# A change to a kernel

A Trainium2 kernel in raw Bass. Each change is traced through the code before it is run; then its result is given, and at the end why.

## The inputs

From the reference program:

~~~python
kernel_name = 'mk_cond_resid_d4_seqx_r4_0424c8'
~~~

The reference program's inputs, by name, type and shape:

~~~text
x: float32 [8, 512, 256]
itok_B_0_2: int32 [8]
itok_B_0_30: int32 [8]
itok_B_0_7: int32 [8]
condB_zX: float32 [8]
condB_zY: float32 [8]
condB_zR: float32 [8]
L0_cond_W1: float32 [256, 64]
L0_cond_b1: float32 [64]
L0_cond_v: float32 [64]
L1_cond_W: float32 [32, 256, 256]
L1_cond_b: float32 [32, 256]
L2_cond_wi: float32 [1024, 256]
L2_cond_wo: float32 [256, 1024]
L2_cond_common_wi_a: float32 [16, 256]
L2_cond_common_wi_b: float32 [1024, 16]
L2_cond_common_wo_a: float32 [16, 1024]
L2_cond_common_wo_b: float32 [256, 16]
L2_cond_experts_wi_a: float32 [8, 16, 256]
L2_cond_experts_wi_b: float32 [8, 1024, 16]
L2_cond_experts_wo_a: float32 [8, 16, 1024]
L2_cond_experts_wo_b: float32 [8, 256, 16]
~~~

## The kernel

This version passes the check below. Parts that the changes do not touch are left out, as marked.

~~~python
from contextlib import ExitStack
import concourse.bass as bass
from concourse import mybir
F32 = mybir.dt.float32
F32R = mybir.dt.float32r
BF16 = mybir.dt.bfloat16
I32 = mybir.dt.int32
ALU = mybir.AluOpType
ACT = mybir.ActivationFunctionType
ds = bass.ds
P = 128
B, S, D = 8, 512, 256
A = 64
F = 1024
C = D // P
J = S // P
KF = F // P
LORA_ALPHA = 2.0
RC = 16
ND = D + 2
NCAT, NEXP = 31, 8
XR = 4
Q = 32
NEG = -1e30
CF_ID, CF_TOK = 0, P
CF_LO, CF_SIGN = CF_TOK + J, CF_TOK + J + 2 + 1
CF_CLO, CF_CSIGN, CF_PICK = CF_SIGN + 3, CF_SIGN + 3 + B, CF_SIGN + 3 + 2 * B
CF_N = CF_PICK + J
CB_ID, CB_LO, CB_UP = 0, P, 2 * P
CB_MASK = 3 * P
CB_HOT = CB_MASK + 3 * J
CB_CSEL = CB_HOT + B
CB_N = CB_CSEL + P
GROUPS = [range(0, 2), range(2, B)]
EX = P + 1
WS = 4
EARLY = 6
ALPHA_N = D + F
BETA_N = F + D
def need(eng, sem, value):
    if isinstance(value, int) and value <= 0:
        return
    eng.wait_ge(sem, value)
def build(nc, xT_d, xn_d, cf_d, cb_d, typeq_d, types_d, ids_d, z_d, w1_d, b1v_d, wc_d, bc_d, wi_d, wo_d,
          la_common_d, la_expert_d, lb_common_d, lb_expert_d, out_d):
    with ExitStack() as ctx:
        def sb(name, shape, dt=F32):
            return ctx.enter_context(nc.sbuf_tensor(name, shape, dt))
        def bank(name):
            return ctx.enter_context(nc.psum_tensor(name, [P, S], F32))
        def sem(name):
            return ctx.enter_context(nc.semaphore(name))
        cf = sb("cf", [P, CF_N])
        cb = sb("cb", [P, CB_N], BF16)
# ... lines 55 to 59 left out
        rowc = sb("rowc", [P, 4])
# ... lines 61 to 73 left out
        diagterm = sb("diagterm", [P, 2, B, P], BF16)
        m3 = [sb(f"m3{g}", [P, S + J], BF16) for g in range(2)]
        scol = [sb(f"scol{g}", [P, J, 3 * Q]) for g in range(2)]
        e_in = sb("e_in", [P, 2, B, J])
        e_all = sb("e_all", [P, 2, B, J])
        zeros = sb("zeros", [P, S], BF16)
        lowest = sb("lowest", [P, 1])
        blockmax = sb("blockmax", [P, 2, J])
        maxcol = sb("maxcol", [P, 2, 1])
        maxtmp = sb("maxtmp", [P, J])
        coef = [sb(f"coef{g}", [P, S], F32R) for g in range(2)]
        e4_hi = sb("e4_hi", [P, J * EX], F32R)
        e4_lo = sb("e4_lo", [P, J * EX], F32R)
# ... lines 87 to 118 left out
        hid_lo = sb("hid_lo", [P, 2, S], F32R)
        x3 = sb("x3", [P, C, S])
        x3_next = sb("x3_next", [P, C, S])
        xT = scratch[:, :].rearrange("p (r c s) -> p r c s", r=XR, c=C)
        t_lin, t_quad, t_y, t_out = (xT[:, i] for i in range(4))
        rowbuf = [x2[:, :, :, :].rearrange("p a c s -> p (a c) s"), scratch[:, 0:4 * S].rearrange("p (a s) -> p a s", a=4)]
        negmax = sb("negmax", [3 * Q, S + J])
        rest = sb("rest", [3 * Q, S + J])
        mid = sb("mid", [3 * Q, S + J], BF16)
        xb = [bank("xb0"), bank("xb1")]
        tb_ = ctx.enter_context(nc.psum_tensor("tb", [P, C, S], F32))
        ob = ctx.enter_context(nc.psum_tensor("ob", [P, C, S], F32))
        rb = [bank("rb0"), bank("rb1")]
        names = """ld_cf ld_cb ld_types ld_z ld_w1 ld_wi ld_wo ld_common ld_xn ld_wc ld_lora ld_ids
        proj_mm score_mm turned tanh_done scol_done sel_done m3_done srow_used
        spread_mm e_in_done e_done coef_raw_done coef_hi_done coef_done
        carry_mm logit_mm num_mm turn_mm l1_mm fold_mm hid_mm out_mm
        h_hi_done exp_done c_hi_done x1_hi_done x2_done x2_hi_done hid_hi_done w_hi_done lin_done wc_hi_done
        h_lo_done e4_hi_done e4_lo_done c_done p_hi_done p_lo_done x1_done x1_lo_done x2_lo_done hid_lo_done w_sum_done
        x3_done quad_done out_done dve_step den_step prod_done
        zeros_done warm_zero end_out end_x3 end_lin end_y end_stored e4_zero ones_done lora_hi_done lora_done wc_res_done wc_lo_done w_lo_done srow_step pick_started mid_done mid_placed row_types y_done near_done shifted diag_step diag_done types_done stored""".split()
        s = {n: sem(n) for n in names}
        end_shifted = [sem(f"end_shifted{c}") for c in range(C)]
        ld_xT = [sem(f"ld_xT{i}") for i in range(XR)]
        block = ctx.enter_context(nc.Block())
        FOLDS = [("wi", 0, 0), ("wi", 1, 0), ("wo", 0), ("wo", 1), ("wi", 0, 1), ("wi", 1, 1), ("wo", 2), ("wo", 3)]
        NFOLD = len(FOLDS)
        fold_at = {f: i for i, f in enumerate(FOLDS)}
        LORA = [(slice(0, D), slice(0, F)), (slice(D, D + F), slice(F, F + D))]
        def group(n):
            return 0 if isinstance(n, int) and n in GROUPS[0] else 1
        def score_bank(g):
            return ob[:, 1, :] if g else tb_[:, 0, :]
        def spread(e4):
            return e4[:, :].rearrange("p (j x) -> p j x", x=EX)[:, :, 0:P:J]
        def wfold(f, part):
            if f[0] == "wi":
                return {"raw": wi, "hi": wi_hi, "lo": wi_lo}[part][:, f[1], f[2] * S:(f[2] + 1) * S]
            return {"raw": wo, "hi": wo_hi, "lo": wo_lo}[part][:, 2 * f[1]:2 * f[1] + 2, :].rearrange("p k d -> p (k d)")
        def near_features(eng, b):
            eng.wait_ge(s["shifted"], 4 * 16 * (b + 1))
            for c in range(C):
                eng.tensor_tensor(x3_next[:, c, :], x3_next[:, c, :], x3[:, 1 - c, :], ALU.add).then_inc(s["near_done"], 1)
        def product(eng, b):
            eng.wait_ge(s["lin_done"], b + 1)
            eng.tensor_tensor(t_lin, t_lin, x3[:, :, :], ALU.mult).then_inc(s["prod_done"], 1)
        @block.sync
        def _(sp):
            def load_xT(b):
                if b >= XR:
                    sp.wait_ge(s["proj_mm"], b - XR + 1)
                sp.dma_start(xT[:, b % XR], xT_d[b]).then_inc(ld_xT[b % XR], 16)
            def load_xn(n, slot):
                if not (isinstance(n, int) and n < 2):
                    sp.wait_ge(s["h_hi_done"], n)
                    sp.wait_ge(s["x1_done"], J * (n - 1))
                sp.dma_start(xn[:, ds(slot, 1)], xn_d[ds(n, 1)].rearrange("b p j d -> p b j d")).then_inc(s["ld_xn"], 16)
            def load_wc(n, slot):
                cat = sp.value_load(ids[0:1, ds(n, 1)], min_val=0, max_val=NCAT)
                need(sp, s["x2_done"], C * (n - 1))
                need(sp, s["wc_lo_done"], n)
                sp.dma_start(wc_raw[:, :, :], wc_d[ds(cat, 1)].rearrange("e p c d -> (e p) c d")).then_inc(s["ld_wc"], 16)
                sp.dma_start(bc[:, ds(slot, 1)], bc_d[ds(cat, 1)].rearrange("e p c -> p e c")).then_inc(s["ld_wc"], 16)
            def load_lora(n):
                expert = sp.value_load(ids[0:1, ds(n + B, 1)], min_val=0, max_val=NEXP - 1)
                need(sp, s["lora_done"], 4 * n)
                for raw, expert_d in ((la_raw, la_expert_d), (lb_raw, lb_expert_d)):
                    sp.dma_start(raw[4 * RC:, :], expert_d[ds(expert, 1)].rearrange("e r n -> (e r) n")).then_inc(s["ld_lora"], 16)
# ... lines 187 to 212 left out
            def shifts(half):
                return (((slice(1, P), slice(0, P - 1)), (slice(0, 1), slice(0, 1))) if half == 0 else
                        ((slice(0, P - 1), slice(1, P)), (slice(P - 1, P), slice(P - 1, P))))
            def shift(b):
                sp.wait_ge(s["x3_done"], b + 1)
                for half in range(C):
                    for to, at in shifts(half):
                        sp.dma_start(x3_next[to, half, :], x3[at, 1 - half, :]).then_inc(s["shifted"], 16)
            def store(n):
                sp.wait_ge(s["out_done"], n + 1)
                sp.dma_start(out_d[ds(n, 1)].rearrange("b p c s -> (b p) c s"), t_out).then_inc(s["stored"], 16)
            def step(b, l3=True, xn_left=True):
                slot = b & 1
                load_lora(b + 1)
                if l3:
                    shift(b - 1)
                load_wc(b + 1, 1 - slot)
                if xn_left:
                    load_xn(b + 2, slot)
                if l3:
                    store(b - 1)
# ... lines 234 to 249 left out
        def _(pe):
            def split_matmul(out, w_hi, w_lo, x_hi, x_lo, first, last):
                pe.matmul(out, w_hi, x_hi, start=first, stop=False)
                pe.matmul(out, w_hi, x_lo, start=False, stop=False)
                return pe.matmul(out, w_lo, x_hi, start=False, stop=last)
            def project(b):
                pe.wait_ge(ld_xT[b % XR], 16 * (b // XR + 1))
                if b >= 2:
                    pe.wait_ge(s["scol_done"], b - 1)
                for c in range(C):
                    mm = pe.matmul(rb[b % 2][0:A, :], w1[:, c, :], xT[:, b % XR, c, :], start=c == 0, stop=c == C - 1)
                mm.then_inc(s["proj_mm"], 1)
            def score(b):
                pe.wait_ge(s["tanh_done"], b + 1)
                for j in range(J):
                    mm = pe.matmul(rb[b % 2][:, j:j + 1], tanhT[:, b % 2, j * P:(j + 1) * P], b1v[:, 1:2],
                                   start=True, stop=True)
                mm.then_inc(s["score_mm"], 1)
            def score_rows(g):
                pe.wait_ge(s["scol_done"], GROUPS[g].stop)
                for j in range(J):
                    mm = pe.transpose(score_bank(g)[0:3 * Q, j * P:(j + 1) * P], scol[g][:, j, :], cf[:, CF_ID:CF_ID + P])
                mm.then_inc(s["turned"], 1)
            def spread_maxima(g):
                pe.wait_ge(s["m3_done"], g + 1)
                pe.wait_ge(s["mid_placed"], g + 1)
                if g:
                    pe.wait_ge(s["x2_done"], C * 2)
                else:
                    pe.wait_ge(s["sel_done"], 1)
                blocks = m3[g][:, S:S + J]
                for b in GROUPS[g]:
                    pe.matmul(xb[1][:, b * J:(b + 1) * J], sel[:, b, :], blocks, start=True, stop=True)
                pe.matmul(xb[1][:, B * J:(B + 1) * J], cb[:, CB_CSEL:CB_CSEL + P], blocks, start=True, stop=True)
                pe.matmul(xb[0][:, :], cb[:, CB_CSEL:CB_CSEL + P], m3[g][:, 0:S], start=True, stop=True)\
                    .then_inc(s["spread_mm"], 1)
            def carry_sums(n):
                need(pe, s["x2_done"], C * n)
                if isinstance(n, int) and n == 0:
                    pe.wait_ge(s["ones_done"], 2)
                if isinstance(n, int) and n in (0, 2):
                    pe.wait_ge(s["coef_raw_done"], group(n) + 1)
                pe.wait_ge(s["e4_lo_done"], n + 1)
                pe.wait_ge(s["h_hi_done"], n + 1)
                pe.wait_ge(s["h_lo_done"], n + 1)
                for j in range(J):
                    cols = slice(j * P, (j + 1) * P)
                    mm = split_matmul(xb[0][:, 0:ND], e4_hi[:, cols], e4_lo[:, cols], h_hi[:, j, :], h_lo[:, j, :],
                                      j == 0, j == J - 1)
                mm.then_inc(s["carry_mm"], 1)
            def logits(n):
                need(pe, s["x2_done"], C * n)
                if isinstance(n, int) and n in (0, 2):
                    pe.wait_ge(s["e_in_done"], group(n) + 1)
                if isinstance(n, int) and n == 0:
                    pe.wait_ge(s["diag_done"], 1)
                pe.matmul(xb[1][:, :], sel[:, ds(n, 1), :].rearrange("p o m -> p (o m)"), m3[group(n)][:, 0:S],
                          start=True, stop=False)
                pe.matmul(xb[1][:, :], cb[:, CB_ID:CB_ID + P], diagmask[:, ds(n, 1), :].broadcast_to([P, J, P]),
                          start=False, stop=True).then_inc(s["logit_mm"], 1)
            def pool_block(n, j):
                if j == 0:
# ... lines 312 to 323 left out
            def turn(n, j):
                pe.wait_ge(s["x1_done"], J * n + j + 1)
                if j == 0:
                    pe.wait_ge(s["w_sum_done"], 2 if isinstance(n, int) and n == 0 else NFOLD * n + NFOLD // 2)
                for c in range(C):
                    mm = pe.transpose(tb_[:, c, j * P:(j + 1) * P], x1n[:, j, c * P:(c + 1) * P], cf[:, CF_ID:CF_ID + P])
                mm.then_inc(s["turn_mm"], 1)
            def layer1(n):
                pe.wait_ge(s["x1_hi_done"], n + 1)
                pe.wait_ge(s["x1_lo_done"], n + 1)
                pe.wait_ge(s["wc_hi_done"], n + 1)
                pe.wait_ge(s["wc_lo_done"], n + 1)
                for co in range(C):
                    for c in range(C):
                        cols = slice(co * P, (co + 1) * P)
                        mm = split_matmul(xb[co][:, :], wc_hi[:, c, cols], wc_lo[:, c, cols], x1_hi[:, c, :], x1_lo[:, c, :],
                                          c == 0, c == C - 1)
                    mm.then_inc(s["l1_mm"], 1)
            def fold(n, f):
                i = fold_at[f]
                if i in (0, 2):
                    pe.wait_ge(s["lora_done"], 4 * n + i + 2)
                first = isinstance(n, int) and n == 0
                if i in ((2, 3) if first else (NFOLD // 2, NFOLD // 2 + 1)):
                    pe.wait_ge(s["x1_lo_done"], n + 1)
                elif first and i < 2:
                    pe.wait_ge(s["srow_used"], 1)
                else:
                    pe.wait_ge(s["w_sum_done"], NFOLD * n + i - 1)
                if f[0] == "wi":
                    mm = pe.matmul(tb_[:, i % 2, :], la[:, f[1] * P:(f[1] + 1) * P], lb[:, f[2] * S:(f[2] + 1) * S],
                                   start=True, stop=True)
                else:
                    for k in range(2):
                        kf = 2 * f[1] + k
                        mm = pe.matmul(tb_[:, i % 2, k * D:(k + 1) * D], la[:, D + kf * P:D + (kf + 1) * P], lb[:, F:F + D],
                                       start=True, stop=True)
                mm.then_inc(s["fold_mm"], 1)
# ... lines 362 to 377 left out
            def output(b, k):
# ... lines 379 to 388 left out
                for c in range(C):
# ... lines 390 to 392 left out
                    if c == 0 and k == KF - 1 and isinstance(b, int) and b == B - 1:
                        mm.then_inc(s["end_out"], 1)
                mm.then_inc(s["out_mm"], 1)
            def keep_warm(count):
                for _ in range(count):
                    pe.matmul(ob[:, 0, :], zeros[:, 0:P], zeros[:, :], start=True, stop=True)
            pe.wait_ge(s["warm_zero"], 1)
            keep_warm(8)
            pe.wait_ge(s["ld_w1"], 32)
# ... lines 402 to 405 left out
            pe.wait_ge(s["ld_cf"], 16)
            score_rows(0)
            project(2)
            project(3)
            score(2)
            score(3)
            project(4)
            keep_warm(4)
            spread_maxima(0)
            project(5)
            carry_sums(0)
            logits(0)
            score(4)
            fold(0, FOLDS[0])
            fold(0, FOLDS[1])
            pool_block(0, 0)
            pool_block(0, 1)
            score(5)
            pool_block(0, 2)
# ... lines 425 to 494 left out
        def _(act):
            def split_h(n):
                act.wait_ge(s["ld_xn"], 16 * (n + 1))
                need(act, s["num_mm"], J * n)
                act.activation(h_hi[:, :, 0:D], xn[:, ds(n & 1, 1)].rearrange("p o j d -> p (o j) d"),
                               ACT.Copy).then_inc(s["h_hi_done"], 1)
            def exps(n):
                act.wait_ge(s["logit_mm"], n + 1)
                need(act, s["p_lo_done"], n)
                for l in range(J):
                    act.activation(p_raw[:, 0, l * P:(l + 1) * P], xb[1][:, l * P:(l + 1) * P], ACT.Exp,
                                   bias=scol[group(n)][:, l, ds(n, 1)]).then_inc(s["exp_done"], 1)
            def round_carry(n):
                act.wait_ge(s["carry_mm"], n + 1)
                need(act, s["num_mm"], J * n)
                act.activation(cs[:, :], xb[0][:, 0:ND], ACT.Copy,
                               scale=cf[:, ds(n + CF_CSIGN, 1)]).then_inc(s["c_hi_done"], 1)
            def spread_exps(g):
                act.wait_ge(s["e_in_done"], g + 1)
                bs = GROUPS[g]
                act.activation(e_all[:, g, bs.start:bs.stop], e_in[:, g, bs.start:bs.stop], ACT.Exp).then_inc(s["e_done"], 1)
                act.activation(p_raw[:, 1, :], xb[0][:, :], ACT.Exp, bias=maxcol[:, g]).then_inc(s["coef_raw_done"], 1)
            def round_coef(g):
                act.wait_ge(s["coef_raw_done"], g + 1)
                act.activation(coef[g][:, :], p_raw[:, 1, :], ACT.Copy,
                               scale=cf[:, CF_SIGN + 2:CF_SIGN + 3]).then_inc(s["coef_hi_done"], 1)
            def start_pick(g):
                act.wait_ge(s["row_types"], 1)
                act.wait_ge(s["srow_step"], 2 * g + 1)
                if g:
                    act.wait_ge(s["m3_done"], g)
                act.activation(negmax[:, 0:S], rowbuf[g][0:3 * Q, 0, :], ACT.Copy,
                               scale=rowc[0:3 * Q, 0:1]).then_inc(s["pick_started"], 1)
            def place_mid(g):
                act.wait_ge(s["mid_done"], g + 1)
                act.activation(m3[g][Q:2 * Q, :], mid[Q:2 * Q, :], ACT.Copy).then_inc(s["mid_placed"], 1)
            def split_x1(n):
                act.wait_ge(s["turn_mm"], J * (n + 1))
                need(act, s["l1_mm"], C * n)
                act.activation(x1_hi[:, :, :], tb_[:, :, :], ACT.Copy).then_inc(s["x1_hi_done"], 1)
            def bias_x2(n):
                need(act, s["x3_done"], n - 1)
                for c in range(C):
                    act.wait_ge(s["l1_mm"], C * n + c + 1)
                    act.activation(x2[:, ds(n & 1, 1), c, :].rearrange("p o s -> p (o s)"), xb[c][:, :], ACT.Identity,
                                   bias=bc[:, ds(n & 1, 1), c]).then_inc(s["x2_done"], 1)
            def split_wc(n):
                act.wait_ge(s["wc_res_done"], 2 * (n + 1))
                need(act, s["l1_mm"], C * n)
                act.activation(wc_hi[:, :, :], wc_raw[:, :, :], ACT.Copy).then_inc(s["wc_hi_done"], 1)
            def round_lora(n, g):
                if g == 0:
                    act.wait_ge(s["ld_lora"], 2 * 16 * (n + 1))
                need(act, s["fold_mm"], NFOLD * n - 2 + 2 * g)
                for i, cols in enumerate(LORA[g]):
                    part, raw = ((la, la_raw), (lb, lb_raw))[i]
                    act.activation(part[:, cols], raw[:, cols], ACT.Copy,
                                   scale=cf[:, CF_SIGN + i:CF_SIGN + i + 1]).then_inc(s["lora_hi_done"], 1)
            def relu_hidden(b, k):
                act.wait_ge(s["hid_mm"], KF * b + k + 1)
                need(act, s["out_mm"], KF * b + k - 1)
                act.activation(hid_hi[:, k % 2, :], rb[k % 2][:, :], ACT.Relu).then_inc(s["hid_hi_done"], 1)
            def split_w(n, i):
                act.wait_ge(s["w_sum_done"], NFOLD * n + i + 1)
                used = KF * n - (KF // 2 if i < NFOLD // 2 else 0)
                need(act, s["hid_mm"] if FOLDS[i][0] == "wi" else s["out_mm"], used)
                act.activation(wfold(FOLDS[i], "hi"), w_sum[:, i % WS, :], ACT.Copy).then_inc(s["w_hi_done"], 1)
            def linear(b):
                act.wait_ge(s["x3_done"], b + 1)
                need(act, s["quad_done"], b)
                if isinstance(b, int) and b == 0:
                    act.wait_ge(s["m3_done"], 2)
                act.activation(t_lin, x3[:, :, :], ACT.Identity, bias=zc[:, 1, ds(b, 1)],
                               scale=zc[:, 2, ds(b, 1)]).then_inc(s["lin_done"], 1)
            def tanh(b):
                act.wait_ge(s["proj_mm"], b + 1)
                if b >= 2:
                    act.wait_ge(s["score_mm"], b - 1)
                act.activation(tanhT[:, b % 2, :], rb[b % 2][0:A, :], ACT.Tanh, bias=b1v[:, 0:1]).then_inc(s["tanh_done"], 1)
            act.wait_ge(s["ld_w1"], 32)
            tanh(0)
            tanh(1)
            split_h(0)
            act.wait_ge(s["ld_cf"], 16)
            start_pick(0)
            tanh(2)
            tanh(3)
            act.wait_ge(s["ld_common"], 2 * 16)
            round_lora(0, 0)
            tanh(4)
            place_mid(0)
            spread_exps(0)
            round_coef(0)
            tanh(5)
            round_carry(0)
            exps(0)
            split_wc(0)
            round_lora(0, 1)
            split_w(0, 0)
            split_w(0, 1)
            tanh(6)
            split_x1(0)
            tanh(7)
            split_h(1)
            split_w(0, 2)
            bias_x2(0)
            split_w(0, 3)
            def step(b, last=False, h_left=True):
                n = b + 1
                first = isinstance(b, int) and b == 0
# ... lines 605 to 660 left out
        def _(v):
            steps = [0]
            def link(ins):
                ins.then_inc(s["dve_step"], 1)
                steps[0] += 1
                v.wait_ge(s["dve_step"], steps[0])
            def scores_in(b):
                g = group(b)
                v.wait_ge(s["score_mm"], b + 1)
                src = rb[b % 2][:, 0:J].rearrange("p (j o) -> p j o", o=1).broadcast_to([P, J, 3])
                v.tensor_copy(scol[g][:, :, b:b + 2 * Q + 1:Q], src).then_inc(s["scol_done"], 1)
            def types_masks():
# ... lines 673 to 677 left out
                link(v.tensor_scalar(batc[:, 2], batc[:, 3], -1.0, 1.0, ALU.mult, ALU.add))
                v.tensor_scalar(batneg[:, :, :], batc[:, 0:3], NEG, None, ALU.mult).then_inc(s["types_done"], 1)
                link(v.tensor_copy(typeq[:, :], typeq_i[:, :]))
                for col in range(2):
# ... lines 682 to 684 left out
                link(v.tensor_scalar(rowneg[:, :], rowc[:, 0:3], NEG, None, ALU.mult))
                v.tensor_scalar(rowc[:, 0:3], rowc[:, 0:3], -1.0, None, ALU.mult).then_inc(s["row_types"], 1)
                v.wait_ge(s["row_types"], 1)
                v.wait_ge(s["ld_cb"], 16)
                link(v.tensor_scalar(blockneg[:, :], cb[:, CB_MASK:CB_MASK + J], rowneg[:, 0:1], None, ALU.mult))
                for t in (1, 2):
                    link(v.scalar_tensor_tensor(out=blockneg[:, :], in0=cb[:, CB_MASK + t * J:CB_MASK + (t + 1) * J],
                                                scalar=rowneg[:, t:t + 1], in1=blockneg[:, :], op0=ALU.mult, op1=ALU.add))
                q3 = slice(3 * Q, 4 * Q)
                for g in range(2):
                    link(v.tensor_copy(m3[g][q3, 0:S].rearrange("p (j t) -> p j t", j=J),
                                       blockneg[q3, :].rearrange("p (j o) -> p j o", o=1).broadcast_to([Q, J, P])))
                    link(v.memset(m3[g][q3, S:S + J], 0.0))
            def counts():
                v.wait_ge(s["ld_cf"], 16)
                link(v.tensor_tensor(cnt_a[:, :], batc[:, 0], batc[:, 1], ALU.subtract))
                link(v.tensor_scalar(cnt_b[:, :], batc[:, 1], float(S + 1), None, ALU.mult))
                link(v.scalar_tensor_tensor(out=cnt_b[:, :], in0=batc[:, 2], scalar=float(S - 1), in1=cnt_b[:, :],
                                            op0=ALU.mult, op1=ALU.add))
                for j in range(J):
                    link(v.scalar_tensor_tensor(out=cnt[:, :, j], in0=cnt_a[:, :], scalar=cf[:, CF_TOK + j:CF_TOK + j + 1],
                                                in1=cnt_b[:, :], op0=ALU.mult, op1=ALU.add))
            def reaction():
                v.wait_ge(s["ld_z"], 16)
                link(v.tensor_tensor(zc[:, 0], z[:, 0], z[:, 1], ALU.add))
                link(v.tensor_scalar(zc[:, 1], zc[:, 0], -2.0, 1.0, ALU.mult, ALU.add))
                link(v.tensor_tensor(zc[:, 1], zc[:, 1], z[:, 2], ALU.add))
                link(v.tensor_scalar(zc[:, 2], z[:, 2], -1.0, None, ALU.mult))
            rows = slice(0, 3 * Q)
            def row_maxima(g):
                premax, postmax = (rowbuf[g][rows, i, :] for i in range(2))
                srow = score_bank(g)[rows, :]
                floor = lowest[rows, :].broadcast_to([3 * Q, S])
                v.wait_ge(s["turned"], g + 1)
                v.tensor_tensor_scan(premax, srow, floor, -3e38, ALU.max, ALU.max).then_inc(s["srow_step"], 1)
                v.tensor_tensor_scan(postmax[:, ::-1], srow[:, ::-1], floor, -3e38, ALU.max, ALU.max)\
                    .then_inc(s["srow_step"], 1)
                v.tensor_reduce(blockmax[rows, g, :], srow.rearrange("p (j t) -> p j t", j=J), mybir.AxisListType.X,
                                ALU.max).then_inc(s["srow_used"], 1)
                v.wait_ge(s["srow_used"], g + 1)
                link(v.tensor_scalar(negmax[:, S:S + J], blockmax[rows, g, :], -1.0, None, ALU.mult))
            def others_maxima(g):
                premax, postmax, exmax = (rowbuf[g][rows, i, :] for i in range(3))
                v.wait_ge(s["srow_step"], 2 * (g + 1))
                link(v.tensor_tensor(exmax[:, 1:S - 1], premax[:, 0:S - 2], postmax[:, 2:S], ALU.max))
                link(v.tensor_copy(exmax[:, 0:1], postmax[:, 1:2]))
                link(v.tensor_copy(exmax[:, S - 1:S], premax[:, S - 2:S - 1]))
            def pick_maxima(g):
                premax, postmax, exmax = (rowbuf[g][rows, i, :] for i in range(3))
                out = negmax[:, 0:S]
                v.wait_ge(s["pick_started"], g + 1)
                link(v.scalar_tensor_tensor(out=out, in0=postmax, scalar=rowc[rows, 1:2], in1=out, op0=ALU.mult, op1=ALU.add))
                link(v.scalar_tensor_tensor(out=out, in0=exmax, scalar=rowc[rows, 2:3], in1=out, op0=ALU.mult, op1=ALU.add))
            def part_maxima(g):
                link(v.tensor_copy(m3[g][rows, :], negmax[:, :]))
                link(v.tensor_tensor(rest[:, :], negmax[:, :], m3[g][rows, :], ALU.subtract))
                v.tensor_copy(mid[:, :], rest[:, :]).then_inc(s["mid_done"], 1)
                v.wait_ge(s["mid_done"], g + 1)
                link(v.tensor_tensor(rest[:, :], rest[:, :], mid[:, :], ALU.subtract))
                v.tensor_copy(m3[g][2 * Q:3 * Q, :], rest[2 * Q:3 * Q, :]).then_inc(s["m3_done"], 1)
            def spread_in(g):
                bs = GROUPS[g]
                v.wait_ge(s["spread_mm"], g + 1)
                link(v.tensor_tensor(maxtmp[:, :], xb[1][:, B * J:(B + 1) * J], cf[:, CF_PICK:CF_PICK + J], ALU.mult))
                link(v.tensor_reduce(maxcol[:, g], maxtmp[:, :], mybir.AxisListType.X, ALU.add))
                v.tensor_tensor(e_in[:, g, bs.start:bs.stop], xb[1][:, bs.start * J:bs.stop * J].rearrange("p (b j) -> p b j", j=J),
                                scol[g][:, :, bs.start:bs.stop].rearrange("p j b -> p b j"), ALU.add).then_inc(s["e_in_done"], 1)
            def split_coef(g):
                v.wait_ge(s["coef_hi_done"], g + 1)
                v.scalar_tensor_tensor(out=coef[g][:, :], in0=p_raw[:, 1, :], scalar=cf[:, CF_LO + 2:CF_LO + 3],
                                       in1=coef[g][:, :].bitcast(F32), op0=ALU.mult, op1=ALU.add).then_inc(s["coef_done"], 1)
            def spread_e(n):
                if isinstance(n, int) and n in (0, 2):
                    v.wait_ge(s["e_done"], group(n) + 1)
                    v.wait_ge(s["e4_zero"], 2)
                need(v, s["carry_mm"], n)
                e = e_all[:, group(n), ds(n, 1), :].rearrange("p o j -> p (o j)").rearrange("p (j o) -> p j o", o=1)\
                    .broadcast_to([P, J, Q])
                v.tensor_scalar(spread(e4_hi), e, 1.0, None, ALU.mult).then_inc(s["e4_hi_done"], 1)
                v.wait_ge(s["e4_hi_done"], n + 1)
                v.tensor_tensor(spread(e4_lo), e, spread(e4_hi).bitcast(F32), ALU.subtract).then_inc(s["e4_lo_done"], 1)
            def split_carry(n):
                v.wait_ge(s["c_hi_done"], n + 1)
                v.scalar_tensor_tensor(out=cs[:, :], in0=xb[0][:, 0:ND], scalar=cf[:, ds(n + CF_CLO, 1)],
                                       in1=cs[:, :].bitcast(F32), op0=ALU.mult, op1=ALU.add).then_inc(s["c_done"], 1)
            def split_p(n):
                v.wait_ge(s["exp_done"], J * (n + 1))
                need(v, s["num_mm"], J * n)
                v.tensor_copy(p_hi[:, :], p_raw[:, 0, :]).then_inc(s["p_hi_done"], 1)
                v.wait_ge(s["p_hi_done"], n + 1)
                v.tensor_tensor(p_lo[:, :], p_raw[:, 0, :], p_hi[:, :].bitcast(F32), ALU.subtract).then_inc(s["p_lo_done"], 1)
            def finish_x1(n, j):
                v.wait_ge(s["num_mm"], J * n + j + 1)
                v.tensor_tensor(den[:, 0, j:j + 1], xb[j % 2][:, D:D + 1], cnt[:, ds(n, 1), j], ALU.mult).then_inc(s["den_step"], 1)
                v.wait_ge(s["den_step"], 2 * (J * n + j) + 1)
                v.reciprocal(den[:, 1, j:j + 1], den[:, 0, j:j + 1]).then_inc(s["den_step"], 1)
                v.wait_ge(s["den_step"], 2 * (J * n + j) + 2)
                need(v, s["turn_mm"], J * (n - 1) + j + 1)
                v.scalar_tensor_tensor(out=x1n[:, j, :], in0=xb[j % 2][:, 0:D], scalar=den[:, 1, j:j + 1],
                                       in1=xn[:, ds(n & 1, 1), j, :].rearrange("p o d -> p (o d)"), op0=ALU.mult,
                                       op1=ALU.add).then_inc(s["x1_done"], 1)
            def split_lora(n, g):
                for i, cols in enumerate(LORA[g]):
                    part, raw = ((la, la_raw), (lb, lb_raw))[i]
                    v.wait_ge(s["lora_hi_done"], 4 * n + 2 * g + i + 1)
                    v.scalar_tensor_tensor(out=part[:, cols], in0=raw[:, cols], scalar=cf[:, CF_LO + i:CF_LO + i + 1],
                                           in1=part[:, cols].bitcast(F32), op0=ALU.mult, op1=ALU.add).then_inc(s["lora_done"], 1)
            def split_x1(n):
                v.wait_ge(s["x1_hi_done"], n + 1)
                need(v, s["l1_mm"], C * n)
                v.tensor_tensor(x1_lo[:, :, :], tb_[:, :, :], x1_hi[:, :, :].bitcast(F32), ALU.subtract).then_inc(s["x1_lo_done"], 1)
            def split_x2(n, chunks=range(C)):
                need(v, s["hid_mm"], KF * n)
                for c in chunks:
                    x2_c = x2[:, ds(n & 1, 1), c, :].rearrange("p o s -> p (o s)")
                    v.wait_ge(s["x2_done"], C * n + c + 1)
                    v.tensor_scalar(x2_hi[:, c, :], x2_c, 1.0, None, ALU.mult).then_inc(s["x2_hi_done"], 1)
                    v.wait_ge(s["x2_hi_done"], C * n + c + 1)
                    v.tensor_tensor(x2_lo[:, c, :], x2_c, x2_hi[:, c, :].bitcast(F32), ALU.subtract).then_inc(s["x2_lo_done"], 1)
            def add_w(n, i):
                v.wait_ge(s["fold_mm"], NFOLD * n + i + 1)
                need(v, s["w_hi_done"], NFOLD * n + i - WS + 1)
                need(v, s["w_lo_done"], NFOLD * n + i - WS + 1)
                v.scalar_tensor_tensor(out=w_sum[:, i % WS, :], in0=tb_[:, i % 2, :], scalar=LORA_ALPHA,
                                       in1=wfold(FOLDS[i], "raw"), op0=ALU.mult, op1=ALU.add).then_inc(s["w_sum_done"], 1)
            def split_hidden(b, k):
                v.wait_ge(s["hid_hi_done"], KF * b + k + 1)
                need(v, s["out_mm"], KF * b + k - 1)
                v.scalar_tensor_tensor(out=hid_lo[:, k % 2, :], in0=rb[k % 2][:, :], scalar=0.0, in1=hid_hi[:, k % 2, :].bitcast(F32),
                                       op0=ALU.max, op1=ALU.subtract).then_inc(s["hid_lo_done"], 1)
            def finish_x3(b):
                v.wait_ge(s["out_mm"], KF * (b + 1))
                need(v, s["lin_done"], b)
                need(v, s["y_done"], 3 * b)
                need(v, s["prod_done"], b)
                need(v, s["near_done"], C * b)
                need(v, s["quad_done"], b)
                v.tensor_tensor(x3[:, :, :], ob[:, :, :], x2[:, ds(b & 1, 1)].rearrange("p o c s -> p (o c) s"),
                                ALU.add).then_inc(s["x3_done"], 1)
            def quadratic(b):
                v.wait_ge(s["prod_done"], b + 1)
                v.wait_ge(s["near_done"], C * (b + 1))
                need(v, s["out_done"], b)
                v.scalar_tensor_tensor(out=t_quad, in0=x3_next[:, :, :], scalar=z[:, 0, ds(b, 1)], in1=t_lin, op0=ALU.mult,
                                       op1=ALU.add).then_inc(s["quad_done"], 1)
            def finish_out(b):
                v.wait_ge(s["y_done"], 3 * (b + 1))
                v.wait_ge(s["quad_done"], b + 1)
                need(v, s["stored"], 16 * b)
                v.scalar_tensor_tensor(out=t_out, in0=t_y, scalar=z[:, 1, ds(b, 1)], in1=t_quad, op0=ALU.mult,
                                       op1=ALU.add).then_inc(s["out_done"], 1)
            def finish_last():
# ... lines 837 to 844 left out
                    v.tensor_tensor(x3[:, c, :], ob[:, c, :], x2[:, b % 2, c, :], ALU.add).then_inc(s["end_x3"], 1)
                v.wait_ge(s["out_done"], b)
                v.wait_ge(s["end_x3"], C)
                for c in range(C):
                    v.wait_ge(s["end_lin"], c + 1)
                    link(v.tensor_tensor(t_lin[:, c, :], t_lin[:, c, :], x3[:, c, :], ALU.mult))
                    link(v.scalar_tensor_tensor(out=t_quad[:, c, :], in0=x3[:, 1 - c, :], scalar=z_x, in1=t_lin[:, c, :],
                                                op0=ALU.mult, op1=ALU.add))
                v.wait_ge(s["stored"], 16 * b)
                for c in (1, 0):
                    v.wait_ge(s["end_y"], 3 * (c + 1))
                    link(v.scalar_tensor_tensor(out=t_quad[:, c, :], in0=t_y[:, c, :], scalar=z_y, in1=t_quad[:, c, :],
                                                op0=ALU.mult, op1=ALU.add))
                    v.wait_ge(end_shifted[c], 2 * 16)
                    v.scalar_tensor_tensor(out=t_out[:, c, :], in0=x3_next[:, c, :], scalar=z_x, in1=t_quad[:, c, :],
                                           op0=ALU.mult, op1=ALU.add).then_inc(s["out_done"], 1)
            v.memset(zeros[:, :], 0.0).then_inc(s["warm_zero"], 1)
            v.memset(scol[0][:, :, :], 0.0).then_inc(s["zeros_done"], 1)
            v.memset(scol[1][:, :, :], 0.0).then_inc(s["zeros_done"], 1)
            v.memset(lowest[:, :], -3e38).then_inc(s["zeros_done"], 1)
            types_masks()
            counts()
            v.wait_ge(s["zeros_done"], 3)
            scores_in(0)
            scores_in(1)
            row_maxima(0)
            others_maxima(0)
            pick_maxima(0)
            scores_in(2)
            scores_in(3)
            part_maxima(0)
            spread_in(0)
            spread_e(0)
            split_lora(0, 0)
            split_coef(0)
            split_carry(0)
            scores_in(4)
            split_p(0)
            v.wait_ge(s["ld_wi"], 16)
            add_w(0, 0)
            finish_x1(0, 0)
            finish_x1(0, 1)
            scores_in(5)
# ... lines 888 to 902 left out
            def step(b, last=False, e_left=True):
# ... lines 904 to 944 left out
                    pick_maxima(1)
                else:
                    quadratic(b - 1)
                split_hidden(b, 6)
                split_x1(n)
                if first:
                    part_maxima(1)
                split_hidden(b, 7)
                if not first:
                    finish_out(b - 1)
                split_x2(n)
                add_w(n, 4)
                add_w(n, 5)
# ... lines 958 to 970 left out
        def _(pool):
            def add_residual(n):
                pool.wait_ge(s["ld_wc"], 32 * (n + 1))
                for c in range(C):
                    diag = wc_raw[:, c, c * P:(c + 1) * P]
                    pool.tensor_tensor(diag, diag, cf[:, CF_ID:CF_ID + P], ALU.add).then_inc(s["wc_res_done"], 1)
            def split_wc(n):
                pool.wait_ge(s["wc_hi_done"], n + 1)
                need(pool, s["l1_mm"], C * n)
                pool.tensor_tensor(wc_lo[:, :, :], wc_raw[:, :, :], wc_hi[:, :, :].bitcast(F32), ALU.subtract).then_inc(s["wc_lo_done"], 1)
            def split_w(n, i):
                pool.wait_ge(s["w_hi_done"], NFOLD * n + i + 1)
                pool.tensor_tensor(wfold(FOLDS[i], "lo"), w_sum[:, i % WS, :], wfold(FOLDS[i], "hi").bitcast(F32),
                                   ALU.subtract).then_inc(s["w_lo_done"], 1)
            def along_tokens(b):
                pool.wait_ge(s["x3_done"], b + 1)
                need(pool, s["out_done"], b)
                ends = ((0, 1), (S - 1, S - 2))
                for t, at in ends:
                    pool.tensor_tensor(t_y[:, :, t:t + 1], x3[:, :, at:at + 1], x3[:, :, at:at + 1],
                                       ALU.add).then_inc(s["y_done"], 1)
                pool.tensor_tensor(t_y[:, :, 1:S - 1], x3[:, :, 0:S - 2], x3[:, :, 2:S], ALU.add).then_inc(s["y_done"], 1)
            def split_h(n):
                pool.wait_ge(s["h_hi_done"], n + 1)
                need(pool, s["num_mm"], J * n)
                pool.tensor_tensor(h_lo[:, :, 0:D], xn[:, ds(n & 1, 1)].rearrange("p o j d -> p (o j) d"),
                                   h_hi[:, :, 0:D].bitcast(F32), ALU.subtract).then_inc(s["h_lo_done"], 1)
            def diagonal_masks():
                pool.wait_ge(s["types_done"], 1)
                terms = (diagmask[:, :, :], diagterm[:, 0], diagterm[:, 1])
                for t, col in enumerate((CB_LO, CB_UP, CB_ID)):
                    pool.tensor_tensor(terms[t], cb[:, col:col + P].rearrange("p (o m) -> p o m", o=1).broadcast_to([P, B, P]),
                                       batneg[:, t].rearrange("p (b o) -> p b o", o=1).broadcast_to([P, B, P]),
                                       ALU.mult).then_inc(s["diag_step"], 1)
                pool.wait_ge(s["diag_step"], 3)
                pool.tensor_tensor(diagmask[:, :, :], diagmask[:, :, :], terms[1], ALU.add).then_inc(s["diag_step"], 1)
                pool.wait_ge(s["diag_step"], 4)
                pool.tensor_tensor(diagmask[:, :, :], diagmask[:, :, :], terms[2], ALU.add).then_inc(s["diag_done"], 1)
            pool.memset(h_lo[:, :, D:ND].bitcast(F32), 0.0).then_inc(s["ones_done"], 1)
            pool.memset(h_hi[:, :, D:ND].bitcast(F32), 1.0).then_inc(s["ones_done"], 1)
            pool.memset(e4_hi[:, :].bitcast(F32), 0.0).then_inc(s["e4_zero"], 1)
            pool.memset(e4_lo[:, :].bitcast(F32), 0.0).then_inc(s["e4_zero"], 1)
            pool.wait_ge(s["ld_cb"], 16)
            pool.tensor_copy(sel[:, :, :], cb[:, CB_HOT:CB_HOT + B].rearrange("p (k o) -> p k o", o=1)
                             .broadcast_to([P, B, P])).then_inc(s["sel_done"], 1)
            diagonal_masks()
            split_h(0)
            pool.wait_ge(s["ld_cf"], 16)
            add_residual(0)
            split_wc(0)
            split_w(0, 0)
            split_w(0, 1)
            split_h(1)
            for i in range(2, EARLY):
                split_w(0, i)
            def step(b, last=False, h_left=True):
                n = b + 1
                for i in range(EARLY, NFOLD):
# ... lines 1029 to 1058 left out
                    pool.tensor_tensor(t_y[:, c, to], x3[:, c, before], x3[:, c, behind], ALU.add).then_inc(s["end_y"], 1)
def kernel(**inputs):
# ... lines 1061 to 1066 left out
    def halves(x, axis):
        x = np.moveaxis(x, axis, -1)
        x = np.moveaxis(x.reshape(x.shape[:-1] + (P, C)), -1, -2)
        return np.moveaxis(x, (-2, -1), (axis, axis + 1))
# ... lines 1071 to 1078 left out
    cb = np.zeros((P, CB_N), np.float32)
# ... lines 1080 to 1124 left out
    for name in ("la_common", "lb_common"):
        arrays[name] = np.tile(arrays[name], (4, 1))
    for name in ("la_expert", "lb_expert"):
        arrays[name] = np.tile(arrays[name], (1, 4, 1))
    nc = bacc.Bacc("TRN2", target_bir_lowering=False, num_devices=1)
    feed, args = {}, []
    for name, array in arrays.items():
        array = np.ascontiguousarray(array)
        feed[f"{name}_dram"] = array
        args.append(nc.dram_tensor(f"{name}_dram", array.shape, mybir.dt.from_np(array.dtype), kind="ExternalInput").ap())
    out = nc.dram_tensor("out_dram", (B, P, C, S), F32, kind="ExternalOutput").ap()
# ... lines 1136 to 1139 left out
~~~

## The check

Each version is built for the chip and then run in the instruction-level simulator with its race detector on. The run must end, and the outputs must be finite and agree with the reference within bounds. A version can fail by a data race, a semaphore race, a deadlock, NaN or inf, wrong values, a read of memory that it has not written, or a refusal by the build. The simulator fills memory that was never written with NaN and refuses most reads of bytes that still belong to an earlier tile.

## Change 1, to the kernel above

~~~diff
--- before.py
+++ after.py
@@ -77,6 +77,8 @@
         e_in = sb("e_in", [P, 2, B, J])
         e_all = sb("e_all", [P, 2, B, J])
         zeros = sb("zeros", [P, S], BF16)
+        tanh_warm = sb("tanh_warm", [P, 1])
+        sel_f = sb("sel_f", [P, 3, P])
         lowest = sb("lowest", [P, 1])
         blockmax = sb("blockmax", [P, 2, J])
         maxcol = sb("maxcol", [P, 2, 1])
@@ -122,7 +124,7 @@
         xT = scratch[:, :].rearrange("p (r c s) -> p r c s", r=XR, c=C)
         t_lin, t_quad, t_y, t_out = (xT[:, i] for i in range(4))
         rowbuf = [x2[:, :, :, :].rearrange("p a c s -> p (a c) s"), scratch[:, 0:4 * S].rearrange("p (a s) -> p a s", a=4)]
-        negmax = sb("negmax", [3 * Q, S + J])
+        negmax = sb("negmax", [P, S + J])
         rest = sb("rest", [3 * Q, S + J])
         mid = sb("mid", [3 * Q, S + J], BF16)
         xb = [bank("xb0"), bank("xb1")]
@@ -136,7 +138,7 @@
         h_hi_done exp_done c_hi_done x1_hi_done x2_done x2_hi_done hid_hi_done w_hi_done lin_done wc_hi_done
         h_lo_done e4_hi_done e4_lo_done c_done p_hi_done p_lo_done x1_done x1_lo_done x2_lo_done hid_lo_done w_sum_done
         x3_done quad_done out_done dve_step den_step prod_done
-        zeros_done warm_zero end_out end_x3 end_lin end_y end_stored e4_zero ones_done lora_hi_done lora_done wc_res_done wc_lo_done w_lo_done srow_step pick_started mid_done mid_placed row_types y_done near_done shifted diag_step diag_done types_done stored""".split()
+        zeros_done warm_zero end_out end_x3 end_lin end_y end_stored e4_zero ones_done lora_hi_done lora_done wc_res_done wc_lo_done w_lo_done srow_step pick_started mid_done mid_placed negmax_done sel_f_done row_types y_done near_done shifted diag_step diag_done types_done stored""".split()
         s = {n: sem(n) for n in names}
         end_shifted = [sem(f"end_shifted{c}") for c in range(C)]
         ld_xT = [sem(f"ld_xT{i}") for i in range(XR)]
@@ -271,12 +273,18 @@
                     mm = pe.transpose(score_bank(g)[0:3 * Q, j * P:(j + 1) * P], scol[g][:, j, :], cf[:, CF_ID:CF_ID + P])
                 mm.then_inc(s["turned"], 1)
             def spread_maxima(g):
+                if g == 0:
+                    pe.wait_ge(s["negmax_done"], 1)
+                    pe.wait_ge(s["sel_f_done"], 4)
+                    blocks = negmax[:, S:S + J]
+                    for b in GROUPS[0]:
+                        pe.matmul(xb[1][:, b * J:(b + 1) * J], sel_f[:, b, :], blocks, start=True, stop=True)
+                    pe.matmul(xb[1][:, B * J:(B + 1) * J], sel_f[:, 2, :], blocks, start=True, stop=True)
+                    pe.matmul(xb[0][:, :], sel_f[:, 2, :], negmax[:, 0:S], start=True, stop=True).then_inc(s["spread_mm"], 1)
+                    return
                 pe.wait_ge(s["m3_done"], g + 1)
                 pe.wait_ge(s["mid_placed"], g + 1)
-                if g:
-                    pe.wait_ge(s["x2_done"], C * 2)
-                else:
-                    pe.wait_ge(s["sel_done"], 1)
+                pe.wait_ge(s["x2_done"], C * 2)
                 blocks = m3[g][:, S:S + J]
                 for b in GROUPS[g]:
                     pe.matmul(xb[1][:, b * J:(b + 1) * J], sel[:, b, :], blocks, start=True, stop=True)
@@ -302,6 +310,9 @@
                 if isinstance(n, int) and n in (0, 2):
                     pe.wait_ge(s["e_in_done"], group(n) + 1)
                 if isinstance(n, int) and n == 0:
+                    pe.wait_ge(s["m3_done"], 1)
+                    pe.wait_ge(s["mid_placed"], 1)
+                    pe.wait_ge(s["sel_done"], 1)
                     pe.wait_ge(s["diag_done"], 1)
                 pe.matmul(xb[1][:, :], sel[:, ds(n, 1), :].rearrange("p o m -> p (o m)"), m3[group(n)][:, 0:S],
                           start=True, stop=False)
@@ -409,12 +420,11 @@
             project(3)
             score(2)
             score(3)
+            spread_maxima(0)
             project(4)
-            keep_warm(4)
-            spread_maxima(0)
-            project(5)
             carry_sums(0)
             logits(0)
+            project(5)
             score(4)
             fold(0, FOLDS[0])
             fold(0, FOLDS[1])
@@ -523,7 +533,7 @@
                 act.wait_ge(s["srow_step"], 2 * g + 1)
                 if g:
                     act.wait_ge(s["m3_done"], g)
-                act.activation(negmax[:, 0:S], rowbuf[g][0:3 * Q, 0, :], ACT.Copy,
+                act.activation(negmax[0:3 * Q, 0:S], rowbuf[g][0:3 * Q, 0, :], ACT.Copy,
                                scale=rowc[0:3 * Q, 0:1]).then_inc(s["pick_started"], 1)
             def place_mid(g):
                 act.wait_ge(s["mid_done"], g + 1)
@@ -571,6 +581,8 @@
                 if b >= 2:
                     act.wait_ge(s["score_mm"], b - 1)
                 act.activation(tanhT[:, b % 2, :], rb[b % 2][0:A, :], ACT.Tanh, bias=b1v[:, 0:1]).then_inc(s["tanh_done"], 1)
+            act.wait_ge(s["warm_zero"], 1)
+            act.activation(tanh_warm[:, :], zeros[:, 0:1], ACT.Tanh)
             act.wait_ge(s["ld_w1"], 32)
             tanh(0)
             tanh(1)
@@ -581,14 +593,14 @@
             tanh(3)
             act.wait_ge(s["ld_common"], 2 * 16)
             round_lora(0, 0)
+            spread_exps(0)
             tanh(4)
             place_mid(0)
-            spread_exps(0)
             round_coef(0)
-            tanh(5)
             round_carry(0)
             exps(0)
             split_wc(0)
+            tanh(5)
             round_lora(0, 1)
             split_w(0, 0)
             split_w(0, 1)
@@ -691,10 +703,10 @@
                     link(v.scalar_tensor_tensor(out=blockneg[:, :], in0=cb[:, CB_MASK + t * J:CB_MASK + (t + 1) * J],
                                                 scalar=rowneg[:, t:t + 1], in1=blockneg[:, :], op0=ALU.mult, op1=ALU.add))
                 q3 = slice(3 * Q, 4 * Q)
-                for g in range(2):
-                    link(v.tensor_copy(m3[g][q3, 0:S].rearrange("p (j t) -> p j t", j=J),
+                for tile in (m3[0], m3[1], negmax):
+                    link(v.tensor_copy(tile[q3, 0:S].rearrange("p (j t) -> p j t", j=J),
                                        blockneg[q3, :].rearrange("p (j o) -> p j o", o=1).broadcast_to([Q, J, P])))
-                    link(v.memset(m3[g][q3, S:S + J], 0.0))
+                    link(v.memset(tile[q3, S:S + J], 0.0))
             def counts():
                 v.wait_ge(s["ld_cf"], 16)
                 link(v.tensor_tensor(cnt_a[:, :], batc[:, 0], batc[:, 1], ALU.subtract))
@@ -722,7 +734,7 @@
                 v.tensor_reduce(blockmax[rows, g, :], srow.rearrange("p (j t) -> p j t", j=J), mybir.AxisListType.X,
                                 ALU.max).then_inc(s["srow_used"], 1)
                 v.wait_ge(s["srow_used"], g + 1)
-                link(v.tensor_scalar(negmax[:, S:S + J], blockmax[rows, g, :], -1.0, None, ALU.mult))
+                link(v.tensor_scalar(negmax[rows, S:S + J], blockmax[rows, g, :], -1.0, None, ALU.mult))
             def others_maxima(g):
                 premax, postmax, exmax = (rowbuf[g][rows, i, :] for i in range(3))
                 v.wait_ge(s["srow_step"], 2 * (g + 1))
@@ -731,13 +743,16 @@
                 link(v.tensor_copy(exmax[:, S - 1:S], premax[:, S - 2:S - 1]))
             def pick_maxima(g):
                 premax, postmax, exmax = (rowbuf[g][rows, i, :] for i in range(3))
-                out = negmax[:, 0:S]
+                out = negmax[rows, 0:S]
                 v.wait_ge(s["pick_started"], g + 1)
                 link(v.scalar_tensor_tensor(out=out, in0=postmax, scalar=rowc[rows, 1:2], in1=out, op0=ALU.mult, op1=ALU.add))
-                link(v.scalar_tensor_tensor(out=out, in0=exmax, scalar=rowc[rows, 2:3], in1=out, op0=ALU.mult, op1=ALU.add))
-            def part_maxima(g):
-                link(v.tensor_copy(m3[g][rows, :], negmax[:, :]))
-                link(v.tensor_tensor(rest[:, :], negmax[:, :], m3[g][rows, :], ALU.subtract))
+                v.scalar_tensor_tensor(out=out, in0=exmax, scalar=rowc[rows, 2:3], in1=out, op0=ALU.mult, op1=ALU.add)\
+                    .then_inc(s["negmax_done"], 1)
+            def part_high(g):
+                v.wait_ge(s["negmax_done"], g + 1)
+                link(v.tensor_copy(m3[g][rows, :], negmax[rows, :]))
+                link(v.tensor_tensor(rest[:, :], negmax[rows, :], m3[g][rows, :], ALU.subtract))
+            def part_rest(g):
                 v.tensor_copy(mid[:, :], rest[:, :]).then_inc(s["mid_done"], 1)
                 v.wait_ge(s["mid_done"], g + 1)
                 link(v.tensor_tensor(rest[:, :], rest[:, :], mid[:, :], ALU.subtract))
@@ -872,12 +887,13 @@
             pick_maxima(0)
             scores_in(2)
             scores_in(3)
-            part_maxima(0)
+            part_high(0)
             spread_in(0)
             spread_e(0)
-            split_lora(0, 0)
+            part_rest(0)
             split_coef(0)
             split_carry(0)
+            split_lora(0, 0)
             scores_in(4)
             split_p(0)
             v.wait_ge(s["ld_wi"], 16)
@@ -948,7 +964,8 @@
                 split_hidden(b, 6)
                 split_x1(n)
                 if first:
-                    part_maxima(1)
+                    part_high(1)
+                    part_rest(1)
                 split_hidden(b, 7)
                 if not first:
                     finish_out(b - 1)
@@ -1010,11 +1027,19 @@
             pool.memset(h_hi[:, :, D:ND].bitcast(F32), 1.0).then_inc(s["ones_done"], 1)
             pool.memset(e4_hi[:, :].bitcast(F32), 0.0).then_inc(s["e4_zero"], 1)
             pool.memset(e4_lo[:, :].bitcast(F32), 0.0).then_inc(s["e4_zero"], 1)
+            pool.memset(sel_f[:, :, :], 0.0).then_inc(s["sel_f_done"], 1)
             pool.wait_ge(s["ld_cb"], 16)
+            pool.wait_ge(s["sel_f_done"], 1)
+            pool.tensor_copy(sel_f[0:Q, 0:2, :], cb[0:Q, CB_HOT:CB_HOT + 2].rearrange("p (k o) -> p k o", o=1)
+                             .broadcast_to([Q, 2, P])).then_inc(s["sel_f_done"], 1)
+            for i, quadrant in enumerate((slice(0, Q), slice(3 * Q, P))):
+                pool.wait_ge(s["sel_f_done"], 2 + i)
+                pool.tensor_copy(sel_f[quadrant, 2, :], cb[quadrant, CB_CSEL:CB_CSEL + P]).then_inc(s["sel_f_done"], 1)
+            pool.wait_ge(s["sel_f_done"], 4)
             pool.tensor_copy(sel[:, :, :], cb[:, CB_HOT:CB_HOT + B].rearrange("p (k o) -> p k o", o=1)
                              .broadcast_to([P, B, P])).then_inc(s["sel_done"], 1)
+            split_h(0)
             diagonal_masks()
-            split_h(0)
             pool.wait_ge(s["ld_cf"], 16)
             add_residual(0)
             split_wc(0)
~~~

### Trace

1. The hunks, in order:
 - New SBUF `tanh_warm` [P,1] and `sel_f` [P,3,P] fp32, 4 + 1536 bytes per partition. `negmax` goes from 96 to 128 partitions with the same bytes per partition.
 - New semaphores `negmax_done` and `sel_f_done`.
 - PE: `spread_maxima(0)` reads fp32 `sel_f` and `negmax` into xb[1], xb[0]. `logits(0)` gains waits on `m3_done`, `mid_placed` and `sel_done`. `spread_maxima(0)` moves up, `project(5)` moves down, `keep_warm(4)` goes.
 - ACT: `start_pick` is sliced to 96 rows, a warming Tanh is added, and `spread_exps(0)`, `tanh(4)`, `place_mid(0)`, `tanh(5)` are reordered.
 - DVE: `types_masks` also fills `negmax` rows 96–127. `pick_maxima` ends on `negmax_done`. `part_maxima` becomes `part_high` and `part_rest`. `split_lora(0, 0)` moves later.
 - Pool: builds `sel_f`, and `split_h(0)` precedes `diagonal_masks()`.

2. Are all 128 rows of `negmax` written before PE reads them? Rows 96–127 get 0:S and S:S+J in the `for tile in (m3[0], m3[1], negmax)` loop, each op linked, so DVE waits for it. Rows 0–95: columns S:S+J come from the linked op in `row_maxima(0)`. Columns 0:S come from ACT, whose `pick_started` DVE awaits, then from two DVE ops. The last increments `negmax_done`, on which PE waits for 1. All earlier writes precede that increment through waits DVE has already passed, so the read is covered.

3. Is `sel_f` complete? The memset raises the count to 1. The copy into [0:Q, 0:2] waits for 1 and gives 2. The loop waits for 2 and gives 3, then waits for 3 and gives 4. PE waits for 4. Pool is the only incrementer and each step waits for the previous one, so no wait can be met by a different increment. The copies start at partitions 0 and 96, read `cb` after `ld_cb`, and touch SBUF only.

4. Are the values the same? `scores_in` writes columns b, b+Q, b+2Q, so rows b, 32+b and 64+b of `negmax` hold three equal copies. The old product summed the high, middle and remaining bf16 parts from those three groups. The new one takes the full fp32 value from rows 0–31 only. Mask rows 96–127 are zero in columns S:S+J, so leaving `CB_HOT` there out of `sel_f` loses nothing in `blocks`. For the coefficient row, `sel_f[:, 2]` keeps quadrants 0 and 3, which hold the value and the mask. Unselected rows are finite: `scol` is zeroed, and the scans take the maximum with real scores or zeros. Zero times finite adds nothing. The exact filling of `cb` is in omitted `kernel` lines; the three copies in `scores_in` support the reading.

5. Are the operands legal? Both are fp32, K = 128, M = 128, N = 4 or 512, and 512 fp32 is one bank. `project` already multiplies fp32 by fp32 at N = 512. Outputs at columns 0:8 and 32:36 of xb[1] are each a single start/stop group, so clearing the bits of the bank destroys no open sum.

6. PE now reads `negmax`, so can `start_pick(1)` or `row_maxima(1)` overwrite it too early? `start_pick(1)` waits `m3_done` ≥ 1, raised by `part_rest(0)`. DVE reaches that after `spread_in(0)`, which waits `spread_mm` ≥ 1 on the last spread matmul. The Trainium skill states that matmuls complete in program order, so all the PE reads are over. `row_maxima(1)` sits later on DVE, behind the same wait. That hazard is closed.

7. Banks. `carry_sums(0)` overwrites xb[0]; it waits `coef_raw_done` ≥ 1, the ACT read of xb[0]. `logits(0)` overwrites xb[1]; it waits `e_in_done` ≥ 1, and the earlier `maxtmp` read is linked before that op. `project(5)` writes rb[1] after `scol_done` ≥ 4, hence after `scores_in(3)`. `score(4)` writes rb[0] after `tanh_done` ≥ 5. `fold(0, ...)` still waits `srow_used` before tb_ bank 0.

8. What went with the old waits in `spread_maxima(0)`? They were `m3_done` 1, `mid_placed` 1 and `sel_done` 1. The next printed PE user of `m3[0]` and `sel` is `logits(0)`, which now has all three. `spread_maxima(1)` follows it on PE and awaits counts of 2.

9. `pick_maxima` lost its final link. `part_high` waits `negmax_done` ≥ g+1 before reading `negmax`, and only `scores_in(2)` and `(3)` lie between at the start. `rest` is linked in `part_high`, and nothing between touches it before `part_rest`. `place_mid` writes m3 rows 32–63 after `mid_done`, which comes after the linked read of m3. `part_rest` writes rows 64–95, so those two are disjoint. x2, aliased by `rowbuf[0]`, is rewritten by `bias_x2(0)` after ACT passed `mid_done`, hence after the last pick.

10. Deadlock. Is there a cycle in the new order?
 - PE: score(3), spread(0) [negmax_done], project(4) [scol_done 3], carry_sums(0), logits(0), project(5), score(4), folds.
 - ACT: round_lora, spread_exps(0) [e_in_done], tanh(4) [proj_mm 5], place_mid(0) [mid_done], round_coef, round_carry [carry_mm], exps [logit_mm], split_wc, tanh(5) [proj_mm 6].
 - DVE: pick(0), scores_in(2), (3), part_high, spread_in [spread_mm], spread_e [e_done], part_rest, split_coef [coef_hi_done], split_carry [c_hi_done], split_lora, scores_in(4) [score_mm 5].

 spread_mm frees spread_in, then spread_exps, then spread_e. That frees part_rest and carry_sums (with `h_lo_done`). project(4) precedes carry_sums and needs only scores_in(2), already past. place_mid frees logits and round_coef. round_carry, exps, split_carry and split_lora follow. score(4) needs tanh(4), which is done. fold(0, wi) needs `lora_done` 2 from split_lora(0, 0), which waits only on ACT's earlier round_lora. tanh(5) precedes `split_w(0, 0)`, and score(5) waits tanh_done 6 after pool_block(0, 1). No cycle appears.

11. Pool order: `split_h(0)` needs ACT's `split_h(0)`, which needs only the load; `diagonal_masks` needs `types_done`. Neither depends on the other. The sync queue's printed `load_xT(7)` wait is proj_mm 4, met before the spread. The omitted sync, `pool_block` and `step` lines are not guessed at.

12. The warming Tanh reads `zeros` after `warm_zero` and writes bytes nobody reads. Two-input DVE ops such as negmax[rows] with m3[rows] both start in quadrant 0. The space total cannot be formed from the printed lines, and growth is 1.5 KiB.

13. Weighing: no fault was met. The riskiest new access is PE's read of `negmax`, later overwritten for group 1. It is closed by `v.wait_ge(s["spread_mm"], g + 1)` ahead of `m3_done`. The remaining doubt is SBUF room and the unseen constants. The forecast is a pass.

Verdict before the run: it passes the check (chance of passing: 88 in 100).

### Result

The version passed the check.

## Why change 1 passed

A near version failed with a data race:

~~~text
PsumBankConflict: PSUM bank conflict (core 0): PE WRITE(xb0) and the earlier PE WRITE(xb0) both use PSUM bank 0, partitions 0-31, and nothing orders them: the earlier instruction is PE instruction #40 and engine PE is only synchronized with PE instructions through #28. PSUM collision: two Tensor Engine matmuls from different row tiles (stationary operands at SBUF partitions 0 and 96, tiling mode 32x128) write the same PSUM bank quadrant (partitions 0-127 and 0-127) without ordering. The PE array runs different row tiles of one tiling mode concurrently; on trn2 this is NRT error 1004 (PSUM_COLLISION) at 4 or more fp32 columns per matmul and silently wrong sums at 1-2 columns.
[cut]
~~~

From that version to this one (the hunks that bear on the fault; 5 others are left out):

~~~diff
--- before.py
+++ after.py
@@ -79,5 +79,5 @@
         zeros = sb("zeros", [P, S], BF16)
         tanh_warm = sb("tanh_warm", [P, 1])
-        sel_f = sb("sel_f", [Q, 3, P])
+        sel_f = sb("sel_f", [P, 3, P])
         lowest = sb("lowest", [P, 1])
         blockmax = sb("blockmax", [P, 2, J])
@@ -125,5 +125,5 @@
         t_lin, t_quad, t_y, t_out = (xT[:, i] for i in range(4))
         rowbuf = [x2[:, :, :, :].rearrange("p a c s -> p (a c) s"), scratch[:, 0:4 * S].rearrange("p (a s) -> p a s", a=4)]
-        negmax = sb("negmax", [3 * Q, S + J])
+        negmax = sb("negmax", [P, S + J])
         rest = sb("rest", [3 * Q, S + J])
         mid = sb("mid", [3 * Q, S + J], BF16)
@@ -276,12 +276,10 @@
                 if g == 0:
                     pe.wait_ge(s["negmax_done"], 1)
-                    pe.wait_ge(s["sel_f_done"], 2)
-                    blocks = negmax[0:Q, S:S + J]
+                    pe.wait_ge(s["sel_f_done"], 4)
+                    blocks = negmax[:, S:S + J]
                     for b in GROUPS[0]:
                         pe.matmul(xb[1][:, b * J:(b + 1) * J], sel_f[:, b, :], blocks, start=True, stop=True)
                     pe.matmul(xb[1][:, B * J:(B + 1) * J], sel_f[:, 2, :], blocks, start=True, stop=True)
-                    pe.matmul(xb[0][:, :], sel_f[:, 2, :], negmax[0:Q, 0:S], start=True, stop=False)
-                    pe.matmul(xb[0][:, :], cb[3 * Q:, CB_CSEL:CB_CSEL + P], m3[0][3 * Q:, 0:S], start=False, stop=True)\
-                        .then_inc(s["spread_mm"], 1)
+                    pe.matmul(xb[0][:, :], sel_f[:, 2, :], negmax[:, 0:S], start=True, stop=True).then_inc(s["spread_mm"], 1)
                     return
                 pe.wait_ge(s["m3_done"], g + 1)
@@ -703,8 +704,8 @@
                                                 scalar=rowneg[:, t:t + 1], in1=blockneg[:, :], op0=ALU.mult, op1=ALU.add))
                 q3 = slice(3 * Q, 4 * Q)
-                for g in range(2):
-                    link(v.tensor_copy(m3[g][q3, 0:S].rearrange("p (j t) -> p j t", j=J),
+                for tile in (m3[0], m3[1], negmax):
+                    link(v.tensor_copy(tile[q3, 0:S].rearrange("p (j t) -> p j t", j=J),
                                        blockneg[q3, :].rearrange("p (j o) -> p j o", o=1).broadcast_to([Q, J, P])))
-                    link(v.memset(m3[g][q3, S:S + J], 0.0))
+                    link(v.memset(tile[q3, S:S + J], 0.0))
             def counts():
                 v.wait_ge(s["ld_cf"], 16)
@@ -1027,12 +1028,17 @@
             pool.memset(e4_hi[:, :].bitcast(F32), 0.0).then_inc(s["e4_zero"], 1)
             pool.memset(e4_lo[:, :].bitcast(F32), 0.0).then_inc(s["e4_zero"], 1)
+            pool.memset(sel_f[:, :, :], 0.0).then_inc(s["sel_f_done"], 1)
             pool.wait_ge(s["ld_cb"], 16)
-            pool.tensor_copy(sel_f[:, 0:2, :], cb[0:Q, CB_HOT:CB_HOT + 2].rearrange("p (k o) -> p k o", o=1)
+            pool.wait_ge(s["sel_f_done"], 1)
+            pool.tensor_copy(sel_f[0:Q, 0:2, :], cb[0:Q, CB_HOT:CB_HOT + 2].rearrange("p (k o) -> p k o", o=1)
                              .broadcast_to([Q, 2, P])).then_inc(s["sel_f_done"], 1)
-            pool.tensor_copy(sel_f[:, 2, :], cb[0:Q, CB_CSEL:CB_CSEL + P]).then_inc(s["sel_f_done"], 1)
+            for i, quadrant in enumerate((slice(0, Q), slice(3 * Q, P))):
+                pool.wait_ge(s["sel_f_done"], 2 + i)
+                pool.tensor_copy(sel_f[quadrant, 2, :], cb[quadrant, CB_CSEL:CB_CSEL + P]).then_inc(s["sel_f_done"], 1)
+            pool.wait_ge(s["sel_f_done"], 4)
             pool.tensor_copy(sel[:, :, :], cb[:, CB_HOT:CB_HOT + B].rearrange("p (k o) -> p k o", o=1)
                              .broadcast_to([P, B, P])).then_inc(s["sel_done"], 1)
+            split_h(0)
             diagonal_masks()
-            split_h(0)
             pool.wait_ge(s["ld_cf"], 16)
             add_residual(0)
~~~

The easiest place to break was the coefficient row in xb[0], which needs quadrant 0 (the value) and quadrant 3 (the mask). This version sums both in one matmul: `pe.matmul(xb[0][:, :], sel_f[:, 2, :], negmax[:, 0:S], start=True, stop=True)`. Its operands span 128 partitions.

The near version used two matmuls: `sel_f[:, 2, :]` on 32 rows from partition 0, then `cb[3 * Q:, CB_CSEL:CB_CSEL + P]` from partition 96 with `start=False`. The message reports writes to xb0 from "stationary operands at SBUF partitions 0 and 96, tiling mode 32x128"; those are these two, for no other printed matmul has a stationary operand at partition 96.

The deciding rule stands in the message and on the PSUM page: different row tiles may not access one PSUM bank at the same time, and software must order them. No wait stood between the pair, and matmul program order did not save it.

The wider matmul holds because its new rows are filled. The `for tile in (m3[0], m3[1], negmax)` loop writes `negmax` rows 96–127. `sel_f` is zeroed, then quadrants 0 and 3 of `sel_f[:, 2, :]` are copied, and PE waits for `sel_f_done` 4. This pass was in the simulator; on the chip it is not run.

The trace in hindsight. The forecast was right. Steps 2 to 5 decided it: written rows, `sel_f_done` to 4, and K = 128 in one group. Step 5 gives K = 128 but never asks about row tiles, the risk the near version hit; step 13 names the `negmax` overwrite as riskiest instead.

Step 10 is false in "needs only scores_in(2)": project(4) also waits for `ld_xT[0]` to reach 32. Step 11 is false in "which needs only the load": on ACT, tanh(0) and tanh(1) stand before `split_h(0)` and wait for `proj_mm` 1 and 2.

Step 4's `CB_CSEL` contents, step 5's fp32 `w1` and `xT`, and step 6's place for `row_maxima(1)` rest on left-out lines. The pass settles the SBUF room and constants for this check.

To carry over. When a selection matmul is narrowed to a few partitions, check whether two matmuls from different row tiles write one PSUM bank quadrant unordered; one full-height matmul avoids that if every added row is written first.
